# A change to a kernel

A Trainium2 kernel in raw Bass. Each change is traced through the code before it is run; then its result is given, and at the end why.

## The inputs

From the reference program:

~~~python
kernel_name = 'mk_xattn_ffn_d1_seqx_r8_8a40aa'
~~~

The reference program's inputs, by name, type and shape:

~~~text
x: float32 [4, 256, 128]
ctx_768: float32 [4, 256, 96]
L0_xattn_q_w: float32 [128, 128]
L0_xattn_q_b: float32 [128]
L0_xattn_kv_w: float32 [96, 256]
L0_xattn_kv_b: float32 [256]
L0_xattn_proj_w: float32 [128, 128]
L0_xattn_proj_b: float32 [128]
L0_ffn_ln1_w: float32 [128]
L0_ffn_ln2_w: float32 [128]
L0_ffn_Wq: float32 [128, 128]
L0_ffn_bq: float32 [128]
L0_ffn_Wk: float32 [128, 32]
L0_ffn_bk: float32 [32]
L0_ffn_Wv: float32 [128, 32]
L0_ffn_bv: float32 [32]
L0_ffn_qn_w: float32 [8]
L0_ffn_kn_w: float32 [8]
L0_ffn_Wg: float32 [8, 8]
L0_ffn_bg: float32 [8]
L0_ffn_Wo: float32 [128, 128]
L0_ffn_bo: float32 [128]
L0_ffn_Wr: float32 [128, 8]
L0_ffn_br: float32 [8]
L0_ffn_W1: float32 [8, 128, 512]
L0_ffn_b1: float32 [8, 512]
L0_ffn_W2: float32 [8, 256, 128]
L0_ffn_b2: float32 [8, 128]
~~~

## The kernel

This version passes the check below. Parts that the changes do not touch are left out, as marked.

~~~python
import numpy as np
import concourse.bass as bass
from concourse import mybir
from contextlib import ExitStack
B, T, C = 4, 256, 128
CD = 96
H, HD = 16, 8
G = 4
E, HID = 8, 256
P = 128
TT = T // P
NT = B * TT
QKV = C + 2 * G * HD
NPART = 3
ROWS = NPART * NPART * HD
KROWS = 96
RING = 3
PRING = 4
UNITS, BEATS = 4, 8
# ... lines 20 to 33 left out
def tuned(nc, x, ctxT, cols, rows, wq, wk, wv, wp, wqkv, wg, wo, wr, w1, w2, bias, ident, tri, rope,
# ... lines 35 to 39 left out
    with ctx:
# ... lines 41 to 59 left out
        IDB = sb("IDB", [P, P], bf16)
# ... lines 61 to 84 left out
        QA = [sb(f"QA{i}", [KROWS, H, T], bf16) for i in range(RING)]
        KA = [sb(f"KA{i}", [KROWS, H, T], bf16) for i in range(RING)]
        VA = [sb(f"VA{i}", [P, TT, H, 32]) for i in range(RING)]
        VB = [sb(f"VB{i}", [P, TT, G, 32]) for i in range(RING)]
        NEGM = sb("NEGM", [P, TT, H])
        MHL = sb("MHL", [P, 2, H, TT], bf16)
        MTS = sb("MTS", [2 * TT * H, P], bf16)
# ... lines 92 to 102 left out
        NH2 = H + G
# ... lines 104 to 145 left out
        MS = ps("MS", 512)
        MSB = MS[:, :].bitcast(bf16)
# ... lines 148 to 150 left out
        ld = {k: sem(f"ld_{k}") for k in ("x0", "x1", "ctx", "cols", "rows", "id", "wqk", "wv", "wp", "wqkv",
                                          "tri", "rope", "wg", "wo", "wr", "w1", "w2", "bias", "rev", "num", "pad")}
        cst = sem("constants_ready")
# ... lines 154 to 165 left out
        mx_taken = sem("mx_taken")
        mhl = sem("mhl")
        m_t = sem("m_t")
        mts = sem("mts")
        m_rows = [sem(f"m_rows{i}") for i in range(RING)]
# ... lines 171 to 183 left out
        stacked = [sem(f"stacked{i}") for i in range(RING)]
        o_sb = sem("o_sb")
        o_t = sem("o_t")
        on = sem("on")
        on_t = sem("on_t")
        ont = sem("ont")
        pj = sem("pj")
# ... lines 191 to 193 left out
        hz = sem("hz")
        hz_t = sem("hz_t")
# ... lines 196 to 201 left out
        qn_t = sem("qn_t")
# ... lines 203 to 209 left out
        h2 = sem("h2")
        h2_t = sem("h2_t")
# ... lines 212 to 220 left out
        ids = sem("ids")
        idx = sem("idx")
        gathered = [sem(f"gathered{j}") for j in range(ET)]
        tr_ps = sem("tr_ps")
        hj = sem("hj")
        u_ps = sem("u_ps")
        tj = sem("tj")
        aj = sem("aj")
        ta_ps = sem("ta_ps")
        at_sb = sem("at_sb")
        y_ps = sem("y_ps")
        done = sem("done")
        scattered = sem("scattered")
        block = ctx.enter_context(nc.Block())
        NE = 2 * B
# ... lines 236 to 253 stand in the diff
                    return g
            return None
        def expert_steps(k, i):
            now = BEATS * k + i
            if now < LAST:
                return [(g, now - START[g]) for g in range(GROUPS) if -1 <= now - START[g] < ET + 3]
            return [(g, s) for g in range(GROUPS) for s in range(-1, ET + 3) if START[g] + s >= LAST]
        def rows_of(n, lo, hi):
            if n < ET:
                return GR[:, n, lo:hi]
            j = n - ET
            return EX[j // 4][:, 2 * C * (j % 4) + lo:2 * C * (j % 4) + hi]
        def has_tile(j):
            return 0 <= j < ET
        def nbanks(e):
            return 16 if e < B else 12
# ... lines 270 to 277 left out
        def banks_before(e):
            return sum(nbanks(i) for i in range(e))
        def ring_uses(e, per=1):
            return (e // RING + 1) * per
        @block.sync
        def _(sp):
# ... lines 284 to 289 left out
            for i in range(RING):
                sp.dma_start(KA[i][ROWS:KROWS, :, :].rearrange("p h t -> p (h t)").bitcast(fp32),
                             ones_row.broadcast_to([KROWS - ROWS, H * T // 2])).then_inc(ld["pad"], 16)
                sp.dma_start(QA[i][ROWS:KROWS, :, :].rearrange("p h t -> p (h t)").bitcast(fp32),
                             zero_row.broadcast_to([KROWS - ROWS, H * T // 2])).then_inc(ld["pad"], 16)
            def stack(e):
                nk = H if e < B else G
# ... lines 297 to 302 left out
                if e >= RING:
                    sp.wait_ge(scores, BEATS * (e - RING + 1))
                sp.wait_ge(q_out, 16 * NPART * (e + 1))
                sp.dma_start(QA[e % RING][0:ROWS, :, :].rearrange("p h t -> p (h t)"),
                             q_rows[e].rearrange("i j (d h) t -> (i j d) (h t)", h=H)).then_inc(stacked[e % RING], 16)
                sp.wait_ge(k_out, 16 * NPART * (e + 1))
                sp.dma_start(KA[e % RING][0:ROWS, 0:nk, :].rearrange("p h t -> p (h t)"),
                             k_e.rearrange("i j (d h) t -> (i j d) (h t)", h=nk)).then_inc(stacked[e % RING], 16)
            for k in range(SLOTS):
                if has(k, B):
                    stack(k)
                if B <= k < NE:
                    stack(k)
            for b in range(B):
                sp.wait_ge(h2, b + 1)
# ... lines 318 to 324 left out
        def _(pool):
            n = [0]
            def link(ins):
                n[0] += 1
                ins.then_inc(pool_step, 1)
                pool.wait_ge(pool_step, n[0])
# ... lines 331 to 335 left out
            pool.tensor_scalar(QBS[:, :], COL[:, C_QB:C_QB + 1], SCALE, None, ALU.mult).then_inc(cst, 1)
            pool.tensor_scalar(QNS[:, :], COL[:, C_QN:C_QN + 1], SCALE, None, ALU.mult).then_inc(cst, 1)
            pool.tensor_scalar(BGH[:, :], COL[:, C_BG:C_BG + 1], 0.5, None, ALU.mult).then_inc(cst, 1)
# ... lines 339 to 344 left out
            def split_rest(e):
                pool.wait_ge(part1, e + 1)
                pool.tensor_tensor(R1[:, :, :], QKF[:, :, :], PT[:, 0, :, :], ALU.subtract).then_inc(rest1, 1)
                pool.wait_ge(rest1, e + 1)
                pool.wait_ge(part2, e + 1)
                pool.tensor_tensor(PT[:, 2, :, :], R1[:, :, :], PT[:, 1, :, :], ALU.subtract).then_inc(part3, 1)
            ln1_rstd(0)
            pool.wait_ge(ld["id"], 16)
            pool.tensor_copy(IDB[:, :], ID[:, :]).then_inc(cst, 1)
            nv = 0
            for i in range(RING):
                for V_, nh in ((VA[i], H), (VB[i], G)):
# ... lines 357 to 362 left out
            for j in range(4):
                pool.tensor_copy(TRIB[:, j, :], TRI[:, :]).then_inc(cst, 1)
# ... lines 365 to 371 left out
            def bias_parts():
# ... lines 373 to 376 left out
                link(pool.tensor_tensor(BF[:, :], BF[:, :], BPT[:, 0, :], ALU.subtract))
                link(pool.tensor_copy(BPT[:, 1, :], BF[:, :]))
                link(pool.tensor_tensor(BPT[:, 2, :], BF[:, :], BPT[:, 1, :], ALU.subtract))
                for c in range(NPART):
                    pool.dma_start(BROW[c:c + 1, :], BPT[:, c, :]).then_inc(bias_rows, 16)
            def ln2_rstd(b):
                pool.wait_ge(mv2, b + 1)
                if b:
                    pool.wait_ge(hz, b)
# ... lines 386 to 390 left out
                for t in range(TT):
                    link(pool.tensor_scalar(Z[:, t, :], X1[:, TT * b + t, :],
                                            MV2[:, t, 0:1], SM2[:, 2, t:t + 1], ALU.subtract, ALU.mult))
# ... lines 394 to 396 left out
            def head_squares(b):
# ... lines 398 to 402 left out
                if b >= RING:
                    pool.wait_ge(pv, BEATS * (B + b - RING + 1))
                for s in range(2):
                    pool.tensor_copy(
                        VB[b % RING][:, :, :, 8 * s:8 * s + 8].rearrange("p k (r s) c -> p k r s c", s=2)[:, :, :, s, :],
                        QKVS[:, :, NH2 * HD:QKV].rearrange("p k (r s c) -> p k r s c", s=2, c=HD)[:, :, :, s, :])\
                        .then_inc(vb, 1)
            def rms3(b):
                pool.wait_ge(ss3, b + 1)
                if b:
                    pool.wait_ge(h2, b)
                rsqrt(SS3[:, 1, :], SS3[:, 0, :], TT, 1.0 / C, 1e-6).then_inc(rstd3, 1)
            def causal(e, i):
                u, kt = i // 2, i % 2
                w = T if kt == 0 else P
                g = BEATS * e + i
                pool.wait_ge(probs, g + 1)
                v = EX[g % PRING][:, 0:4 * w].rearrange("p (j t) -> p j t", j=4)[:, :, 0:P]
                pool.affine_select(out=v, in_=v, pattern=[[0, 4], [1, P]], compare_op=ALU.is_ge, fill=0.0,
                                   base=0, channel_multiplier=-1).then_inc(masked, 1)
# ... lines 423 to 427 left out
            def gather(g, j):
                if j == 0:
                    pool.wait_ge(idx, g + 1)
                    if g:
                        pool.wait_ge(pv, BEATS * NE)
                    for b in range(B * g // GROUPS, B * (g + 1) // GROUPS):
                        pool.wait_ge(h_stored[b], 16)
                pool.indirect_dma_start(rows_of(ET * g + j, 0, 2 * C), None, h_rows[g],
                                        bass.IndirectOffsetOnAxis(IDX[g][:, 0, j:j + 1], 0))\
                    .then_inc(gathered[j], 16)
            def scatter(g, j):
                pool.wait_ge(done, ET * g + j + 1)
                pool.indirect_dma_start(out, bass.IndirectOffsetOnAxis(IDX[g][:, 1, j:j + 1], 0),
                                        rows_of(ET * g + j, C, 2 * C), None, bounds_check=B * T - 1, oob_is_err=False)\
                    .then_inc(scattered, 16)
            for k in range(SLOTS):
# ... lines 444 to 451 stand in the diff
                    if i == 1 and has(k, B) and k:
                        split_rest(k)
                    b = at("qn_t", k, i)
                    if b is not None:
                        split_rest(b + 4)
                    b = at("pj", k, i)
                    if b is not None:
                        ln2_rstd(b)
                    b = at("wo", k, i)
                    if b is not None:
                        pool.wait_ge(xp, b + 1)
                        pool.tensor_tensor(HR[:, TT * b:TT * b + TT, 1, :], X1[:, TT * b:TT * b + TT, :],
                                           XP[:, :, :], ALU.add).then_inc(rr, 1)
                        rms3(b)
                    if k == 2 and i == 4:
                        bias_parts()
                    for g in range(GROUPS):
                        n0 = BEATS * k + i - ROUTE[g] - GATHER_LAG
# ... lines 470 to 481 left out
        def _(act):
            n = [0]
            def link(ins):
                n[0] += 1
                ins.then_inc(act_step, 1)
                act.wait_ge(act_step, n[0])
# ... lines 488 to 495 left out
            act.dma_start(WO[:, :], wo).then_inc(ld["wo"], 16)
# ... lines 497 to 502 left out
            def split(e):
# ... lines 504 to 507 left out
                act.activation(PT[:, 0, :, :], QKF[:, :, :], ACT.Copy).then_inc(part1, 1)
                act.wait_ge(rest1, e + 1)
                act.activation(PT[:, 1, :, :], R1[:, :, :], ACT.Copy).then_inc(part2, 1)
            def expert_step(g, s):
                if has_tile(s + 1):
                    n = ET * g + s + 1
                    act.wait_ge(tr_ps, n + 1)
                    if n >= 2:
                        act.wait_ge(u_ps, n - 1)
                    act.activation(HJ[n % 2][:, :], TRJ, ACT.Copy, scale=COL[:, C_LN2:C_LN2 + 1])\
                        .then_inc(hj, 1)
                if has_tile(s):
                    n = ET * g + s
                    act.wait_ge(u_ps, n + 1)
                    if n >= 2:
                        act.wait_ge(aj, n - 1)
                    act.activation(TJ[n % 2][:, :], U[n % 2][:, HID:2 * HID], ACT.Tanh, scale=0.5).then_inc(tj, 1)
            def qkf_free(e):
                if e:
                    act.wait_ge(rest1, e)
# ... lines 528 to 541 stand in the diff
                            act.wait_ge(qk_ps, k)
                        act.activation(XNT[:, :], MS[:, 0:T], ACT.Copy).then_inc(xnt, 1)
                    if i == 1 and has(k, B):
                        act.wait_ge(qk_ps, k + 1)
                        act.wait_ge(cst, 1)
                        act.wait_ge(ld["cols"], 16)
                        qkf_free(k)
                        act.activation(QKF[:, 0, :], MS[:, 0:T], ACT.Identity, bias=QBS[:, :], scale=SCALE)
                        act.activation(QKF[:, 1, :], MS[:, T:2 * T], ACT.Identity,
                                       bias=COL[:, C_KB:C_KB + 1]).then_inc(qkf, 1)
                        split(k)
                    b = at("hz_t", k, i)
                    if b is not None:
                        act.wait_ge(hz_t, b + 1)
                        if b:
                            act.wait_ge(qkv_ps, b)
                        act.activation(HT[:, :], MS[:, 0:T], ACT.Copy, scale=COL[:, C_LN1:C_LN1 + 1]).then_inc(ht, 1)
                    b = at("qn_t", k, i)
                    if b is not None:
                        act.wait_ge(qn_t, b + 1)
                        qkf_free(b + 4)
                        act.activation(QKF[:, 0, :], MS[:, 0:T], ACT.Copy, scale=QNS[:, :])
                        act.activation(QKF[0:G * HD, 1, :], MS[0:G * HD, T:2 * T], ACT.Copy,
                                       scale=COL[0:G * HD, C_KN:C_KN + 1]).then_inc(qkf, 1)
                        split(b + 4)
                    b = at("wo", k, i)
                    if b is not None:
# ... lines 569 to 575 left out
                    b = at("h2_t", k, i)
                    if b is not None:
                        act.wait_ge(h2_t, b + 1)
                        if b:
                            act.wait_ge(lg_ps, b)
                        act.activation(H2T[:, :], MS[:, 0:T], ACT.Copy,
                                       scale=COL[:, C_LN2:C_LN2 + 1]).then_inc(h2t, 1)
                    b = at("o_sb", k, i)
                    if b is not None:
                        act.wait_ge(pv, BEATS * (b + 1))
                        if b:
                            act.wait_ge(o_t, b)
                        act.activation(OS[:, :], O[:, :], ACT.Copy).then_inc(o_sb, 1)
                    b = at("on_t", k, i)
                    if b is not None:
                        act.wait_ge(on_t, b + 1)
                        if 3 < k <= 7:
                            act.wait_ge(pj, b)
                        elif k > 7:
                            act.wait_ge(gated, b - 4)
                            act.wait_ge(gate_ps, b - 4)
                        act.activation(ONT[:, :], MS[:, 0:T], ACT.Copy).then_inc(ont, 1)
                    b = at("gate", k, i)
                    if b is not None:
                        act.wait_ge(gate_ps, b + 1)
                        if b:
# ... lines 602 to 617 stand in the diff
                expert_step(g, s)
        @block.vector
        def _(dve):
            n = [0]
            def link(ins):
                n[0] += 1
                ins.then_inc(dve_step, 1)
                dve.wait_ge(dve_step, n[0])
            def statistics(src, st, mv):
                for t in range(TT):
                    last = dve.bn_stats(st[:, t, :], src[:, t, :])
                link(last)
                for t in range(TT):
                    last = dve.bn_aggr(mv[:, t, :], st[:, t, :])
                return last
            def maxima(e, k):
                heads, q, w = bank_of(e, k)
                g = banks_before(e) + k
                if k == 0 and e:
                    dve.wait_ge(mhl, e)
                dve.wait_ge(mx_scores, g + 1)
# ... lines 639 to 644 stand in the diff
                dve.wait_ge(ld["rows"], 16)
                if b >= RING:
                    dve.wait_ge(pv, BEATS * (b - RING + 1))
                for s in range(2):
                    for t in range(TT):
                        last = dve.tensor_tensor(
                            VA[b % RING][:, t, :, 8 * s:8 * s + 8]
                            .rearrange("p (r s j) c -> p r s j c", s=2, j=4)[:, :, s, :, :],
                            MS[:, C * t:C * t + C].rearrange("p (r s j c) -> p r s j c", s=2, j=4, c=HD)[:, :, s, :, :],
                            ROW[:, R_VB:R_VB + C].rearrange("p (r s j c) -> p r s j c", s=2, j=4, c=HD)[:, :, s, :, :],
                            ALU.add)
                last.then_inc(va, 1)
            def total(out_, in_):
                return dve.tensor_reduce(out=out_, in_=in_, axis=AX.X, op=ALU.add)
            def route(g):
                oh_ = OH[:, GT_ * g:GT_ * g + GT_, :]
# ... lines 661 to 686 left out
                dve.tensor_tensor(SLOT[:, 2, :], SLOT[:, 0, :], SLOT[:, 1, :], ALU.subtract)
# ... lines 688 to 713 left out
                    n = ET * g + s - 1
                    dve.wait_ge(ta_ps, n + 1)
                    if n >= 2:
                        dve.wait_ge(y_ps, n - 1)
                    dve.tensor_copy(AT[n % 2][:, :], TA).then_inc(at_sb, 1)
                if has_tile(s - 2):
                    n = ET * g + s - 2
                    dve.wait_ge(y_ps, n + 1)
                    dve.scalar_tensor_tensor(rows_of(n, C, 2 * C), Y, 0.5, rows_of(n, C, 2 * C),
                                             ALU.mult, ALU.add).then_inc(done, 1)
            for k in range(SLOTS):
                for i in range(BEATS):
                    if i == 0 and has(k, B):
                        b = k
                        dve.wait_ge(ld["x1" if b else "x0"], 16)
# ... lines 729 to 737 stand in the diff
                        if b:
                            dve.wait_ge(xn_t, b)
                        for t in range(TT):
                            last = dve.tensor_scalar(XN[:, t, :], X[:, TT * b + t, :], MV1[:, t, 0:1],
                                                     SM1[:, 0, t:t + 1], ALU.subtract, ALU.mult)
                        last.then_inc(xn, 1)
                    if i == 3 and has(k, B):
                        values(k)
                    b = at("qkv", k, i)
                    if b is not None:
                        dve.wait_ge(qkv_ps, b + 1)
                        if b:
                            dve.wait_ge(sq, b)
                            dve.wait_ge(vb, 2 * b)
                        dve.tensor_tensor(QKVS[:, :, :], MS[:, 0:TT * QKV].rearrange("p (t c) -> p t c", t=TT),
                                          ROW[:, None, R_BQKV:R_BQKV + QKV].broadcast_to([P, TT, QKV]), ALU.add)                            .then_inc(qkvs, 1)
                        dve.wait_ge(qkvs, b + 1)
                        dve.wait_ge(ld["rope"], 16)
                        qk = QKVS[:, :, 0:NH2 * HD].rearrange("p t (c h) -> p t c h", c=HD)
                        hh = HD // 2
                        dve.tensor_tensor(ROT[:, :, :, :], qk,
                                          ROPE[:, :, 0, :, None].broadcast_to([P, TT, HD, NH2]), ALU.mult)
                        dve.tensor_tensor(ROTS[:, :, 0:hh, :], qk[:, :, hh:HD, :],
                                          ROPE[:, :, 1, 0:hh, None].broadcast_to([P, TT, hh, NH2]), ALU.mult)
# ... lines 762 to 767 stand in the diff
                        dve.wait_ge(ssq, b + 1)
                        link(dve.tensor_scalar(SSQ[:, :], SSQ[:, :], 1.0 / HD, 1e-6, ALU.mult, ALU.add))
                        link(dve.tensor_scalar(RQ[:, :].bitcast(i32), SSQ[:, :].bitcast(i32), 1, None,
                                               ALU.logical_shift_right))
                        link(dve.tensor_scalar(RQ[:, :].bitcast(i32), RQ[:, :].bitcast(i32), -1.0, float(0x5F3759DF),
                                               ALU.mult, ALU.add))
                        for _ in range(NEWTON):
                            link(dve.scalar_tensor_tensor(RT[:, :], RQ[:, :], -0.5, RQ[:, :], ALU.mult, ALU.mult))
                            link(dve.tensor_tensor(RT[:, :], RT[:, :], SSQ[:, :], ALU.mult))
                            link(dve.scalar_tensor_tensor(RQ[:, :], RT[:, :], 1.5, RQ[:, :], ALU.add, ALU.mult))
                        if b:
                            dve.wait_ge(qn_t, b)
                        rq_ = RQ[:, :].rearrange("p (t h) -> p t h", t=TT)
                        dve.tensor_tensor(QN[:, :, 0:C].rearrange("p t (c h) -> p t c h", c=HD), ROT[:, :, :, 0:H],
                                          rq_[:, :, None, 0:H].broadcast_to([P, TT, HD, H]), ALU.mult)
                        dve.tensor_tensor(QN[:, :, C:C + G * HD].rearrange("p t (c h) -> p t c h", c=HD),
                                          ROT[:, :, :, H:NH2],
                                          rq_[:, :, None, H:NH2].broadcast_to([P, TT, HD, G]), ALU.mult).then_inc(qn, 1)
                    b = at("wo", k, i)
                    if b is not None:
                        dve.wait_ge(wo_ps, b + 1)
                        dve.wait_ge(z_ready, b + 1)
                        if b:
                            dve.wait_ge(h2, b)
# ... lines 792 to 795 left out
                    b = at("h2", k, i)
                    if b is not None:
# ... lines 798 to 800 left out
                        last.then_inc(h2, 1)
                    b = at("router", k, i)
                    if b is not None:
# ... lines 804 to 815 left out
                    b = at("o_t", k, i)
                    if b is not None:
                        dve.wait_ge(o_t, b + 1)
                        if b:
                            dve.wait_ge(on_t, b)
                        v = MS[:, :].rearrange("p (a c) -> p a c", c=32)
                        link(dve.reciprocal(RC[:, :, :], v[:, :, 16:18]))
                        dve.tensor_tensor(ON[:, :, :].rearrange("p a (s c) -> p a s c", s=2),
                                          v[:, :, 0:16].rearrange("p a (s c) -> p a s c", s=2),
                                          RC[:, :, :, None].broadcast_to([P, 16, 2, HD]), ALU.mult).then_inc(on, 1)
                    b = at("pj", k, i)
                    if b is not None:
                        dve.wait_ge(pj, b + 1)
                        dve.wait_ge(xb_ready, 1)
                        if b:
                            dve.wait_ge(z_ready, b)
                        dve.tensor_tensor(X1[:, TT * b:TT * b + TT, :],
                                          MS[:, 0:T].rearrange("p (t c) -> p t c", t=TT),
                                          XB[:, TT * b:TT * b + TT, :], ALU.add).then_inc(x1, 1)
                        dve.wait_ge(x1, b + 1)
                        link(statistics(X1[:, TT * b:TT * b + TT, :], ST2, MV2))
                        var = MV2[:, :, 1]
# ... lines 838 to 843 stand in the diff
                        for t in range(TT):
                            last = dve.tensor_scalar(HZ[:, t, :], X1[:, TT * b + t, :], MV2[:, t, 0:1],
                                                     SM2[:, 3, t:t + 1], ALU.subtract, ALU.mult)
                        last.then_inc(hz, 1)
                    b = at("gate", k, i)
                    if b is not None:
                        dve.wait_ge(th, b + 1)
# ... lines 851 to 863 stand in the diff
                    g = routing(k, i, 2)
                    if g is not None:
                        indices(g)
                    for g, s in expert_steps(k, i):
                        expert_step(g, s)
            for g, s in expert_steps(SLOTS, 0):
                expert_step(g, s)
        @block.tensor
        def _(pe):
            last_reader = [None]
            def take_misc(reader, count):
                if last_reader[0]:
                    pe.wait_ge(*last_reader[0])
                last_reader[0] = (reader, count)
            def mm(out_, lhsT, rhs, start=True, stop=True, **kw):
                return nc.tensor.matmul(out_, lhsT, rhs, start=start, stop=stop, **kw)
# ... lines 880 to 883 left out
            def score_beat(e, i):
                u, kt = i // 2, i % 2
                g = BEATS * e + i
                if i == 0:
                    pe.wait_ge(m_rows[e % RING], 32 * ring_uses(e))
                    if e == B:
                        pe.wait_ge(ld["tri"], 16)
                if g >= 2:
                    pe.wait_ge(probs, g - 1)
                qa, ka = QA[e % RING], KA[e % RING]
                for j in range(4):
                    if e < B:
                        last = mm(S[g % 2][:, T * j:T * j + T], ka[:, 4 * u + j, P * kt:P * kt + P], qa[:, 4 * u + j, :])
                    elif kt == 0:
                        if j % 2 == 0:
                            last = mm(S[g % 2][:, T * j:T * j + 2 * T], ka[:, u, 0:P],
                                      qa[:, 4 * u + j:4 * u + j + 2, :])
                    elif j == 0:
                        last = mm(S[g % 2][:, 0:4 * P], ka[:, u, P:T], qa[:, 4 * u:4 * u + 4, P:T])
                last.then_inc(scores, 1)
            def max_bank(e, k):
                heads, q, w = bank_of(e, k)
                g = banks_before(e) + k
                if k == 0:
                    pe.wait_ge(stacked[e % RING], 32 * ring_uses(e))
                    if e == 0:
                        pe.wait_ge(ld["pad"], 32 * RING)
                if g >= 2:
                    pe.wait_ge(mx_taken, g - 1)
                qa, ka, m = QA[e % RING], KA[e % RING], MX[g % 2]
                causal = e >= B
                for n_, h in enumerate(heads):
                    last = mm(m[:, w * n_:w * n_ + w], qa[:, h, P * q:P * q + P], ka[:, h if e < B else h // 4, 0:w],
                              stop=not causal, skip_group_check=causal, start=not causal or n_ == 0)
                if causal:
                    if e == B and k == 0:
                        pe.wait_ge(cst, 8)
                    nh = len(heads)
                    last = mm(m[:, 0:nh * w].rearrange("p (h t) -> p h t", t=w)[:, :, w - P:w], IDB[:, :],
                              TRIB[:, 0:nh, :], start=False, skip_group_check=True)
                last.then_inc(mx_scores, 1)
            def pv_beat(e, i):
                u, kt = i // 2, i % 2
                g = BEATS * e + i
                r, s = u // 2, u % 2
                if i == 0:
                    if e < B:
                        pe.wait_ge(va, e + 1)
                    else:
                        pe.wait_ge(vb, 2 * (e - B + 1))
                    if e:
                        pe.wait_ge(o_sb, e)
                if e < B:
                    pe.wait_ge(probs, g + 1)
                else:
                    pe.wait_ge(masked, g - BEATS * B + 1)
                w, q0 = (T, 0) if e < B or kt == 0 else (P, P)
                for j in range(4):
                    V_ = VA[e % RING][:, kt, 4 * u + j, :] if e < B else VB[(e - B) % RING][:, kt, u, :]
                    last = mm(O[32 * j:32 * j + 32, T * r + q0:T * r + q0 + w], V_,
                              EX[g % PRING][:, w * j:w * j + w], start=s == 0 and kt == 0, stop=s == 1 and kt == 1,
                              tile_position=(0, 32 * j), skip_group_check=True)
                last.then_inc(pv, 1)
            def rank_tokens(g):
                if g == 0:
                    pe.wait_ge(route_cst, 2)
                    pe.wait_ge(mx_taken, banks_before(NE))
# ... lines 951 to 979 left out
            def expert_step(g, s):
                if s == -1:
                    load_expert(g, 0)
                    load_expert(g, 1)
                    if g == 0:
# ... lines 985 to 987 left out
                        pe.wait_ge(probs, BEATS * NE)
# ... lines 989 to 1008 left out
                        pe.wait_ge(at_sb, n)
                    for c in range(2):
                        last = nc.tensor.transpose(TA[:, P * c:P * c + P], AJ[n % 2][:, P * c:P * c + P],
                                                   ID[:, :])
                    last.then_inc(ta_ps, 1)
                if has_tile(s - 2):
                    n = ET * g + s - 2
                    pe.wait_ge(at_sb, n + 1)
                    if n:
                        pe.wait_ge(done, n)
                    else:
                        pe.wait_ge(o_sb, NE)
                    mm(Y, ONEB[0:KROWS, :], BROW[:, bass.ds(expert[n] * BIAS + 2 * HID, C)], stop=False)
                    for c in range(2):
                        last = mm(Y, AT[n % 2][:, P * c:P * c + P],
                                  W2F[:, bass.ds(expert[n] * (2 * C) + C * c, C)], start=False, stop=c == 1)
# ... lines 1025 to 1040 stand in the diff
                        take_misc(xnt, k + 1)
                        pe.wait_ge(xn, k + 1)
                        transposes(xn_t, XN)
                    if i == 1 and has(k, B):
                        if k == 0:
                            pe.wait_ge(ld["wqk"], 32)
                            pe.wait_ge(ld["ctx"], 16)
                        take_misc(qkf, k + 1)
                        mm(MS[:, 0:T], WQ[:, :], XNT[:, :])
                        mm(MS[:, T:2 * T], WK[:, :], CT[:, T * k:T * k + T]).then_inc(qk_ps, 1)
                    if i == 3 and has(k, B):
                        if k == 0:
                            pe.wait_ge(ld["wv"], 16)
                        take_misc(va, k + 1)
                        for t in range(TT):
                            last = mm(MS[:, C * t:C * t + C], CT[:, T * k + P * t:T * k + P * t + P], WV[:, :])
                        last.then_inc(v_ps, 1)
                    b = at("hz_t", k, i)
                    if b is not None:
                        take_misc(ht, b + 1)
                        pe.wait_ge(hz, b + 1)
                        transposes(hz_t, HZ)
                    b = at("qkv", k, i)
                    if b is not None:
                        if k == 4:
                            pe.wait_ge(ld["wqkv"], 16)
                        take_misc(qkvs, b + 1)
# ... lines 1068 to 1070 left out
                    b = at("qn_t", k, i)
                    if b is not None:
                        take_misc(qkf, k + 1)
# ... lines 1074 to 1078 left out
                        last.then_inc(qn_t, 1)
                    b = at("wo", k, i)
                    if b is not None:
                        take_misc(xp, b + 1)
                        pe.wait_ge(gated, b + 1)
                        if b == 0:
                            pe.wait_ge(ld["wo"], 16)
# ... lines 1086 to 1088 left out
                    b = at("h2_t", k, i)
                    if b is not None:
                        take_misc(h2t, b + 1)
                        pe.wait_ge(h2, b + 1)
                        transposes(h2_t, HR[:, TT * b:TT * b + TT, 0, :])
                    b = at("router", k, i)
                    if b is not None:
                        if b == 0:
                            pe.wait_ge(ld["wr"], 16)
                        take_misc(oh, b + 1)
# ... lines 1099 to 1102 left out
                    b = at("o_t", k, i)
                    if b is not None:
                        take_misc(on, b + 1)
                        pe.wait_ge(o_sb, b + 1)
# ... lines 1107 to 1110 left out
                        last.then_inc(o_t, 1)
                    b = at("on_t", k, i)
                    if b is not None:
                        take_misc(ont, b + 1)
                        pe.wait_ge(on, b + 1)
                        for t in range(TT):
                            last = nc.tensor.transpose(MS[:, P * t:P * t + P],
                                                       ON[:, 8 * t:8 * t + 8, :].rearrange("p a c -> p (a c)"), ID[:, :])
                        last.then_inc(on_t, 1)
                    b = at("pj", k, i)
                    if b is not None:
                        if k == 3:
                            pe.wait_ge(ld["wp"], 16)
                        take_misc(x1, b + 1)
                        pe.wait_ge(ont, b + 1)
                        for t in range(TT):
                            last = mm(MS[:, C * t:C * t + C], ONT[:, P * t:P * t + P], WP[:, :])
                        last.then_inc(pj, 1)
                    b = at("gate", k, i)
                    if b is not None:
                        if k == 7:
                            pe.wait_ge(ld["wg"], 16)
# ... lines 1133 to 1145 stand in the diff
                    g = routing(k, i, 1)
                    if g is not None:
                        name_slots(g)
                    for g, s in expert_steps(k, i):
                        expert_step(g, s)
            for g, s in expert_steps(SLOTS, 0):
                expert_step(g, s)
_INS = ("x", "ctxT", "cols", "rows", "wq", "wk", "wv", "wp", "wqkv", "wg", "wo", "wr", "w1", "w2", "bias",
        "ident", "tri", "rope", "revs", "numbers", "ones_row", "zero_row")
def rope_table():
    inv = (1.0 / 10000.0 ** (np.arange(0, HD, 2, dtype=np.float32) / HD)).astype(np.float32)
    f = np.arange(T, dtype=np.float32)[:, None] * inv[None, :]
    c, s = np.cos(f).astype(np.float32), np.sin(f).astype(np.float32)
    return np.stack([np.concatenate([c, c], 1), np.concatenate([-s, s], 1)], 1)
def layout(x, ctx_768, L0_xattn_q_w, L0_xattn_q_b, L0_xattn_kv_w, L0_xattn_kv_b, L0_xattn_proj_w,
           L0_xattn_proj_b, L0_ffn_ln1_w, L0_ffn_ln2_w, L0_ffn_Wq, L0_ffn_bq, L0_ffn_Wk, L0_ffn_bk,
# ... lines 1162 to 1178 left out
    cols[:, C_QN] = np.repeat(L0_ffn_qn_w, H)
    cols[:G * HD, C_KN] = np.repeat(L0_ffn_kn_w, G)
    cols[:, C_BG] = np.tile(L0_ffn_bg, H)
# ... lines 1182 to 1185 left out
    for h in range(H):
        wg[HD * h:HD * h + HD, HD * h:HD * h + HD] = L0_ffn_Wg
    ii = np.arange(P)
    d = {
# ... lines 1190 to 1195 left out
        "wg": wg, "wo": by_quadrant(L0_ffn_Wo), "wr": L0_ffn_Wr,
# ... lines 1197 to 1204 left out
        "ones_row": np.full((1, H * T // 2), 0x3F803F80, np.uint32).view(f),
        "zero_row": np.zeros((1, H * T // 2), f),
    }
    return {k: np.ascontiguousarray(v) for k, v in d.items()}
def program(nc, shapes):
    aps = [nc.dram_tensor(f"in_{k}", s, d, kind="ExternalInput").ap() for k, s, d in shapes]
    bf16 = mybir.dt.bfloat16
    q_rows = nc.dram_tensor("q_rows", [2 * B, NPART, NPART, H * HD, T], bf16, kind="Internal").ap()
    k_rows = nc.dram_tensor("k_rows", [B, NPART, NPART, H * HD, T], bf16, kind="Internal").ap()
# ... lines 1214 to 1226 left out
~~~

## The check

Each version is built for the chip and then run in the instruction-level simulator with its race detector on. The run must end, and the outputs must be finite and agree with the reference within bounds. A version can fail by a data race, a semaphore race, a deadlock, NaN or inf, wrong values, a read of memory that it has not written, or a refusal by the build. The simulator fills memory that was never written with NaN and refuses most reads of bytes that still belong to an earlier tile.

## Change 1, to the kernel above

~~~diff
--- before.py
+++ after.py
@@ -236,18 +236,27 @@
         SLOTS = NE + 4
         def has(i, n=NE):
             return 0 <= i < n
-        AT1 = {"pj": 4, "hz_t": 6, "qkv": 7, "qn_t": 10}
-        AT2 = {"gate": 4, "wo": 6, "h2": 7, "h2_t": 8, "router": 9}
-        BOTH = {"o_sb": 1, "o_t": 2, "on_t": 3}
+        AT1 = {"pj": 6, "hz": 7, "hz_t": 8, "qkv": 9, "norms": 10, "qn_t": 11}
+        AT2 = {"gate": 6, "wo": 8, "h2": 9, "h2_t": 10, "router": 11}
+        BOTH = {"o_sb": 3, "o_t": 4, "on_t": 5}
         def at(step, k, i):
             for table, first, n in ((AT1, 0, B), (AT2, B, B), (BOTH, 0, NE)):
                 if step in table:
                     b, beat = divmod(BEATS * (k - 3 - first) + i - table[step], BEATS)
                     return b if beat == 0 and has(b, n) else None
-        ROUTE = (9 * BEATS + 3, 11 * BEATS + 2)
-        START = (10 * BEATS, 11 * BEATS + 5)
+        ROUTE = (9 * BEATS + 4, 11 * BEATS + 4)
+        START = (10 * BEATS + 3, 11 * BEATS + 8)
         GATHER_LAG = 3
         LAST = SLOTS * BEATS
+        LAG = 2
+        def attention_at(k, i, behind=0):
+            g = BEATS * (k - 2) + i - LAG - behind
+            return divmod(g, BEATS) if 0 <= g < BEATS * NE else None
+        def banks_at(k, i):
+            if not has(k - 1):
+                return ()
+            n = nbanks(k - 1)
+            return range(n * i // BEATS, n * (i + 1) // BEATS)
         def routing(k, i, lag=0):
             for g in range(GROUPS):
                 if BEATS * k + i == ROUTE[g] + lag:
@@ -444,8 +453,9 @@
                 for i in range(BEATS):
                     if i == 0 and has(k, B) and k:
                         ln1_rstd(k)
-                    if B <= k - 2 < NE:
-                        causal(k - 2, i)
+                    now = attention_at(k, i)
+                    if now and now[0] >= B:
+                        causal(*now)
                     b = at("qkv", k, i)
                     if b is not None:
                         head_squares(b)
@@ -528,14 +538,25 @@
                     act.wait_ge(part1, e)
             for k in range(SLOTS):
                 for i in range(BEATS):
-                    if has(k - 2):
-                        e = k - 2
-                        g = BEATS * e + i
-                        w = 4 * T if e < B or i % 2 == 0 else 4 * P
+                    if attention_at(k, i):
+                        e, beat = attention_at(k, i)
+                        g = BEATS * e + beat
+                        w = 4 * T if e < B or beat % 2 == 0 else 4 * P
                         act.wait_ge(scores, g + 1)
                         if g >= PRING:
                             act.wait_ge(pv, g - PRING + 1)
                         act.activation(EX[g % PRING][:, 0:w], S[g % 2][:, 0:w], ACT.Exp).then_inc(probs, 1)
+                    if i == 0 and has(k - 2):
+                        e = k - 2
+                        act.wait_ge(m_t, e + 1)
+                        if e:
+                            act.wait_ge(m_rows[(e - 1) % RING], 32 * ring_uses(e - 1))
+                        act.activation(MTS[:, :], MSB[0:2 * TT * H, 0:P], ACT.Copy).then_inc(mts, 1)
+                        act.wait_ge(mts, e + 1)
+                        for part in range(2):
+                            r = ROWS + part
+                            act.dma_start(QA[e % RING][r:r + 1, :, :].rearrange("p h (q t) -> p (h q) t", q=TT),
+                                          MTS[part * TT * H:(part + 1) * TT * H, :]).then_inc(m_rows[e % RING], 16)
                     if i == 0 and has(k, B):
                         act.wait_ge(xn_t, k + 1)
                         if k:
@@ -602,16 +623,6 @@
                             act.wait_ge(gated, b)
                             act.wait_ge(ss3, b)
                         act.activation(TH[:, :], MS[:, 0:T], ACT.Tanh, bias=BGH[:, :], scale=0.5).then_inc(th, 1)
-                    if i == 6 and has(k - 1):
-                        act.wait_ge(m_t, k)
-                        if k > 1:
-                            act.wait_ge(m_rows[(k - 2) % RING], 32 * ring_uses(k - 2))
-                        act.activation(MTS[:, :], MSB[0:2 * TT * H, 0:P], ACT.Copy).then_inc(mts, 1)
-                        act.wait_ge(mts, k)
-                        for part in range(2):
-                            r = ROWS + part
-                            act.dma_start(QA[(k - 1) % RING][r:r + 1, :, :].rearrange("p h (q t) -> p (h q) t", q=TT),
-                                          MTS[part * TT * H:(part + 1) * TT * H, :]).then_inc(m_rows[(k - 1) % RING], 16)
                     for g, s in expert_steps(k, i):
                         expert_step(g, s)
             for g, s in expert_steps(SLOTS, 0):
@@ -639,6 +650,13 @@
                 dve.tensor_reduce(out=NEGM[:, q, heads[0]:heads[-1] + 1],
                                   in_=MX[g % 2][:, 0:len(heads) * w].rearrange("p (h t) -> p h t", t=w),
                                   axis=AX.X, op=ALU.max, negate=True).then_inc(mx_taken, 1)
+            def minus_maxima(e):
+                dve.wait_ge(mx_taken, banks_before(e + 1))
+                if e:
+                    dve.wait_ge(m_t, e)
+                link(dve.tensor_copy(MHL[:, 0, :, :], NEGM[:, :, :].rearrange("p q h -> p h q")))
+                dve.tensor_tensor(MHL[:, 1, :, :], NEGM[:, :, :].rearrange("p q h -> p h q"), MHL[:, 0, :, :],
+                                  ALU.subtract).then_inc(mhl, 1)
             def values(b):
                 dve.wait_ge(v_ps, b + 1)
                 dve.wait_ge(va_zero, 4 * (b % RING) + 2)
@@ -729,9 +747,10 @@
                         if b:
                             dve.wait_ge(rstd1, b)
                         statistics(X[:, TT * b:TT * b + TT, :], ST, MV1).then_inc(mv1, 1)
-                    if has(k - 1):
-                        for kk in range(3 * i, min(3 * i + 3, nbanks(k - 1))):
-                            maxima(k - 1, kk)
+                    if i == 0 and has(k - 2):
+                        minus_maxima(k - 2)
+                    for kk in banks_at(k, i):
+                        maxima(k - 1, kk)
                     if i == 0 and has(k, B):
                         b = k
                         dve.wait_ge(rstd1, b + 1)
@@ -762,6 +781,8 @@
                         link(dve.tensor_tensor(ROTS[:, :, hh:HD, :], qk[:, :, 0:hh, :],
                                                ROPE[:, :, 1, hh:HD, None].broadcast_to([P, TT, hh, NH2]), ALU.mult))
                         link(dve.tensor_tensor(ROT[:, :, :, :], ROT[:, :, :, :], ROTS[:, :, :, :], ALU.add))
+                    b = at("norms", k, i)
+                    if b is not None:
                         dve.wait_ge(sq, b + 1)
                         dve.tensor_reduce(out=SSQ[:, :], in_=SQ[:, :, :].rearrange("p t (c h) -> p t h c", c=HD),
                                           axis=AX.X, op=ALU.add).then_inc(ssq, 1)
@@ -838,6 +859,8 @@
                         link(dve.tensor_scalar(SM2[:, 1, :], var, 1e-5, 1e-6, ALU.add, ALU.mult))
                         dve.tensor_scalar(SM2[:, 0, :], var, 1e-5, None, ALU.add)
                         dve.tensor_tensor(SM2[:, 1, :], SM2[:, 1, :], var, ALU.add).then_inc(mv2, 1)
+                    b = at("hz", k, i)
+                    if b is not None:
                         dve.wait_ge(rstd2, b + 1)
                         if b:
                             dve.wait_ge(hz_t, b)
@@ -851,13 +874,6 @@
                         if b:
                             dve.wait_ge(wo_ps, b)
                         dve.scalar_tensor_tensor(GT[:, :], TH[:, :], 1.0, ONT[:, :], ALU.add, ALU.mult)                            .then_inc(gated, 1)
-                    if i == 6 and has(k - 1):
-                        dve.wait_ge(mx_taken, banks_before(k))
-                        if k > 1:
-                            dve.wait_ge(m_t, k - 1)
-                        link(dve.tensor_copy(MHL[:, 0, :, :], NEGM[:, :, :].rearrange("p q h -> p h q")))
-                        dve.tensor_tensor(MHL[:, 1, :, :], NEGM[:, :, :].rearrange("p q h -> p h q"), MHL[:, 0, :, :],
-                                          ALU.subtract)                            .then_inc(mhl, 1)
                     g = routing(k, i)
                     if g is not None:
                         route(g)
@@ -1025,16 +1041,22 @@
                     last.then_inc(y_ps, 1)
             for k in range(SLOTS):
                 for i in range(BEATS):
-                    g = BEATS * (k - 2) + i - 2
-                    steps = ([lambda: score_beat(k - 2, i)] if has(k - 2) else []) \
-                        + ([lambda: pv_beat(g // BEATS, g % BEATS)] if 0 <= g < BEATS * NE else [])
-                    if has(k - 1):
-                        for kk in range(3 * i, min(3 * i + 3, nbanks(k - 1))):
-                            max_bank(k - 1, kk)
-                            if steps:
-                                steps.pop(0)()
-                    for step in steps:
-                        step()
+                    banks = list(banks_at(k, i))
+                    for kk in banks[:1]:
+                        max_bank(k - 1, kk)
+                    if attention_at(k, i):
+                        score_beat(*attention_at(k, i))
+                    for kk in banks[1:]:
+                        max_bank(k - 1, kk)
+                    if i == 0 and has(k - 2):
+                        take_misc(mts, k - 1)
+                        pe.wait_ge(mhl, k - 1)
+                        if k == 2:
+                            pe.wait_ge(cst, 4)
+                        nc.tensor.transpose(MSB[0:2 * TT * H, 0:P], MHL[:, :, :, :].rearrange("p a h t -> p (a h t)"),
+                                            IDB[:, :]).then_inc(m_t, 1)
+                    if attention_at(k, i, 2):
+                        pv_beat(*attention_at(k, i, 2))
                     if i == 0 and has(k, B):
                         if k == 0:
                             pe.wait_ge(ld["id"], 16)
@@ -1133,13 +1155,6 @@
                         take_misc(th, b + 1)
                         pe.wait_ge(ont, b + 5)
                         mm(MS[:, 0:T], WG[:, :], ONT[:, :]).then_inc(gate_ps, 1)
-                    if i == 6 and has(k - 1):
-                        take_misc(mts, k)
-                        pe.wait_ge(mhl, k)
-                        if k == 1:
-                            pe.wait_ge(cst, 4)
-                        nc.tensor.transpose(MSB[0:2 * TT * H, 0:P], MHL[:, :, :, :].rearrange("p a h t -> p (a h t)"),
-                                            IDB[:, :]).then_inc(m_t, 1)
                     g = routing(k, i)
                     if g is not None:
                         rank_tokens(g)
~~~

### Trace

1. Hunks in order.
 - Tables: beats of AT1, AT2, BOTH, ROUTE and START move; "hz" and "norms" become steps; `LAG`, `attention_at`, `banks_at` are new.
 - Pool: `causal` follows `attention_at`.
 - ACT: exponentials follow `attention_at`; the MTS copy and two `m_rows` DMAs move from beat 6 of slot e+1 to beat 0 of slot e+2.
 - DVE: `minus_maxima` replaces the beat-6 block (NEGM, MHL, `mhl`); maxima follow `banks_at`; norms and hz move to their own beats.
 - PE: banks, scores, MHL transpose (MS, `m_t`) and pv are reordered; the old beat-6 transpose is removed.

2. Times. `at` gives pj at (b+3,6), hz (b+3,7), hz_t (b+4,0), qkv (b+4,1), norms (b+4,2), qn_t (b+4,3). AT2 gives gate (b+7,6), wo (b+8,0), h2 (b+8,1), h2_t (b+8,2), router (b+8,3). BOTH gives o_sb (e+3,3), o_t (e+3,4), on_t (e+3,5). Scores of e run from (e+2,2) to (e+3,1), pv from (e+2,4) to (e+3,3). The last score, g=63, is time 81; the last pv is 83; the last router is 91, inside SLOTS*BEATS=96.

3. Does `banks_at` cover every bank once? For n=16 it gives 2i and 2i+1. For n=12 the ranges are 0..1, 1..3, 3..4, 4..6, 6..7, 7..9, 9..10, 10..12. PE and DVE use the same ranges. PE bank g waits `mx_taken` g-1, so bank g-2 is evacuated. At (7,3), e=6, bank 5 needs bank 3, reduced by DVE at (7,2). Covered.

4. Maxima hand-over. At (k,0) with e=k-2, DVE waits `mx_taken, banks_before(e + 1)`, which slot e+1 completes, and `m_t, e` before rewriting MHL. Its copy is linked, so the subtract reads landed data. `maxima(e+1, 0)` then waits `mhl, e+1`, so NEGM is not overwritten early. PE waits `mhl, k-1`, transposes and raises `m_t` to k-1; ACT waits `m_t, e+1`, the same number. First trip k=2: PE waits `cst` 4, and QBS, QNS, BGH, IDB are the four Pool increments. Last trip k=9: e=7, counts of 8.

5. Could that beat cycle? PE's bank 1 of slot k needs only the previous item's banks taken. DVE reduces bank 0 after `minus_maxima`, which needs no PE work of this beat. The XN transpose follows the MHL transpose on PE, and DVE's XN follows its maxima. ACT copies MTS before XNT. The orders agree.

6. MTS and QA rows. ACT waits `m_rows[(e-1)%3]` at 32 per use, so both DMAs reading MTS have landed before it is rewritten; then it waits its own `mts` before the new DMAs. Does a row write overtake `max_bank(e)`, which reads all 96 partitions of QA? `m_t` e+1 follows `mhl`, which follows every `mx_taken` and so every matmul of e. Score beat 0 at (e+2,2) waits `m_rows`. A later stack waits `scores` 8*(e-2), all reads of item e-3.
 The third use sees old shift rows in `max_bank`. They are the landed rows of e-3; the order of this read relative to the new rows is unchanged, and the new row subtracts the same shifted maximum.

7. MS ownership. PE order in a slot: beat 0 mts, xnt, ht, xp; beat 1 qkf or qkvs; beat 2 h2t; beat 3 va, qkf or oh; beat 4 on; beat 5 ont; beat 6 x1 or th. Each goes through `take_misc`, which waits for the previous reader. XN serves k=0..3, hz_t k=4..7, wo k=8..11, so beat 0 holds at most two. ACT issues in that same order. The Trainium skill makes simultaneous bank access by two engines an error; these waits exclude it.

8. EX ring and O. `exp` g waits pv g-3, meaning pv g-4 is finished; PE issued it two beats earlier. Score g waits exp g-2. At (e+3,3) PE issues the last pv of e, ACT then runs o_sb, and pv beat 0 of e+1 at (e+3,4) waits `o_sb, e+1`. No premature overwrite.

9. Is there a Pool cycle at `head_squares(3)`? At (7,1) Pool waits `pv` 8*(4+3-3+1)=40. pv 39 needs `masked` 8, the mask of g=39. At (7,1) `attention_at` gives 8*5+1-2=39, and `causal` precedes `head_squares`, so that mask is already issued. PE reaches pv 39 at (7,3) before its qn_t; score 41 there needs exp 39, which ACT issues at (7,1). DVE's reductions precede norms within a beat, so even a late `sq` does not stop bank 3. The wait is met; it closes with the mask in the same beat.

10. `values(3)` at (3,3) waits `pv` 8; PE issues pv 7 at (3,3), before the V matmul. The split at (7,3): ACT runs exp 41 before waiting `rest1`, so Pool can do causal 41 and then split_rest. That closes too.

11. The split steps. Does norms read stale ROT? The final ROT add is linked at qkv, and SSQ is waited on through `ssq`. SQ is next written only after the next `qkvs`, which DVE raises after ssq. hz reads MV2 and SM2 one beat later; DVE's next statistics come at (b+4,6), and Pool's next SM2 write waits `hz`. HZ waits `hz_t, b`, from the transpose at (b+3,0). The PE wqkv wait at k==4 now lands on b=0, the first use.

12. ONT and gate. For e=4, k=7, ACT waits `pj, 4`, raised at (6,6). For e=5, k=8, it waits `gated` and `gate_ps` 1, raised at (7,6). Gate b=0 waits `ont` 5, produced at (7,5). TH for b waits `ss3, b`, from wo b-1 at (b+7,0). GT waits `wo_ps, b`, the same slot. All earlier in program order.

13. Tail. Router b=1 is time 75 and ROUTE 76; router b=3 is 91 and ROUTE 92. Indices come at 78 and 94, gathers from 79 and 95; expert preload at 82 and 95. At 82 PE waits `probs` 64, whose score was issued at 81. Gather 1 waits pv 64, issued at 83. The first Y use is 85 and waits `o_sb` 8, issued at 83. START1-START0 stays 13, and every printed engine loop uses `expert_steps`, tail included. The Pool's scatter placement and the banks used by `rank_tokens` are left out, so nothing is claimed on them.

14. No printed step yields a fault. The riskiest new access is the ACT DMA into QA rows 72 and 73 at beat 0, closed by `act.wait_ge(m_t, e + 1)` before it and `pe.wait_ge(m_rows[e % RING], 32 * ring_uses(e))` after it. The tightest ordering is Pool at (7,1), closed by `causal(*now)` ahead of `head_squares`. The expected outcome is a pass, with the unseen tail lines as the remaining doubt.

Verdict before the run: it passes the check (chance of passing: 85 in 100).

### Result

The version passed the check.

## Why change 1 passed

A near version deadlocked:

~~~text
DeadlockException: Deadlock detected!
simulate(): machine quiescent with 12 timeline(s) still parked — deadlock:
  Core 0: ACT waits for PE, PE waits for ACT.
  Core 0: ACT is stuck at I-645 (EventSemaphore, just before kernel.py:553): xn_t (Sem145) is 2 and must be >= 3. PE I-2245 (Matmult, kernel.py:898) would add 1, but comes 2 instructions after I-2243, where PE is stuck; 1 more instruction would add to it.
  Core 0: PE is stuck at I-2243 (EventSemaphore, just before kernel.py:898): mts (Sem137) is 0 and must be >= 1. ACT I-648 (Activation, kernel.py:620) would add 1, but comes 2 instructions after I-645, where ACT is stuck; 7 more instructions would add to it.
[cut]
~~~

From that version to this one:

~~~diff
--- before.py
+++ after.py
@@ -547,4 +547,15 @@
                             act.wait_ge(pv, g - PRING + 1)
                         act.activation(EX[g % PRING][:, 0:w], S[g % 2][:, 0:w], ACT.Exp).then_inc(probs, 1)
+                    if i == 0 and has(k - 2):
+                        e = k - 2
+                        act.wait_ge(m_t, e + 1)
+                        if e:
+                            act.wait_ge(m_rows[(e - 1) % RING], 32 * ring_uses(e - 1))
+                        act.activation(MTS[:, :], MSB[0:2 * TT * H, 0:P], ACT.Copy).then_inc(mts, 1)
+                        act.wait_ge(mts, e + 1)
+                        for part in range(2):
+                            r = ROWS + part
+                            act.dma_start(QA[e % RING][r:r + 1, :, :].rearrange("p h (q t) -> p (h q) t", q=TT),
+                                          MTS[part * TT * H:(part + 1) * TT * H, :]).then_inc(m_rows[e % RING], 16)
                     if i == 0 and has(k, B):
                         act.wait_ge(xn_t, k + 1)
@@ -613,15 +624,4 @@
                             act.wait_ge(ss3, b)
                         act.activation(TH[:, :], MS[:, 0:T], ACT.Tanh, bias=BGH[:, :], scale=0.5).then_inc(th, 1)
-                    if i == 0 and has(k - 2):
-                        e = k - 2
-                        act.wait_ge(m_t, e + 1)
-                        if e:
-                            act.wait_ge(m_rows[(e - 1) % RING], 32 * ring_uses(e - 1))
-                        act.activation(MTS[:, :], MSB[0:2 * TT * H, 0:P], ACT.Copy).then_inc(mts, 1)
-                        act.wait_ge(mts, e + 1)
-                        for part in range(2):
-                            r = ROWS + part
-                            act.dma_start(QA[e % RING][r:r + 1, :, :].rearrange("p h (q t) -> p (h q) t", q=TT),
-                                          MTS[part * TT * H:(part + 1) * TT * H, :]).then_inc(m_rows[e % RING], 16)
                     for g, s in expert_steps(k, i):
                         expert_step(g, s)
~~~

The easiest place to break is the queue order of the shared buffer MS at beat 0 of slots 2 and 3, where both the MHL transpose and the XN transpose pass through it. PE issues the MHL transpose first, after `take_misc(mts, k - 1)`. It then calls `take_misc(xnt, k + 1)`, which waits for the previous reader, `mts` at k-1. So ACT must copy MTS out of MS before it waits for the XN transpose. In this version the block under `if i == 0 and has(k - 2):` stands before `act.wait_ge(xn_t, k + 1)`, so the two queues agree.

The near version has the same block after the Tanh into TH. Its message fits slot 2: ACT is parked with `xn_t` at 2, needing 3, and the MTS activation (I-648) lies behind that wait. PE is parked with `mts` at 0, needing 1, and the matmul that would raise `xn_t` (I-2245) lies behind that. Each waits for an instruction behind the other's wait.

The rule comes from the code and the message: each engine waits in its own program order, so producer and consumer must meet a shared buffer's hand-overs in one order. Deadlock in the near version was simulated; its behaviour on a chip was not run.

The trace in hindsight. The forecast was right. Step 5 decided it with "ACT copies MTS before XNT", and step 7 generalised it: the one line order that separates the two versions.

Step 6 is too narrow in "The third use sees old shift rows": nothing printed resets QA rows 72 and 73, so the second use of a ring entry (e=3 in `QA[0]`) already sees them. Its "subtracts the same shifted maximum" leaves out a consequence: the maximum is of the score plus the old row, while the new row replaces that old row, leaving a per-query offset.

Step 13 is false in "every printed engine loop uses `expert_steps`": ACT, DVE and PE do, but the printed sync loop does not.

Step 12's source for `ss3` and step 11's SQ claim rest on left-out lines. The pass settles the tail doubt for the simulator only.

To carry over. When a copy out of a shared PSUM buffer is moved to another beat, compare the order of its hand-overs on the writing queue with the order of the reads on the reading queue within that beat. The place of the copy ahead of or behind a neighbour's wait can decide between progress and deadlock.
